# A change to a kernel

A Trainium2 kernel in raw Bass. Each change is traced through the code before it is run; then its result is given, and at the end why.

## The inputs

From the reference program:

~~~python
kernel_name = 'mk_recurrent_d1_jaxref_r8_971093'
_drawn_inputs = setup_inputs
def setup_inputs(seed: int=0):
    np.random.seed(seed)
    _w = jnp.asarray
    def _L0_attn_setup():
        import jax, jax.numpy as jnp
        import numpy as np
        B, C, D, H = (2, 256, 128, 16)
        HE = D // H
        key = jax.random.key(seed)
        k1, k2, k3, k4, k5 = jax.random.split(key, 5)
        s = 0.02
        return {'x': jax.random.normal(k1, (B, C, D), dtype=jnp.float32), 'Wqkv': jax.random.normal(k2, (HE, 3 * HE), dtype=jnp.float32) * s, 'bqkv': jax.random.normal(k3, (3 * HE,), dtype=jnp.float32) * s, 'Wr': jax.random.normal(k4, (D, D), dtype=jnp.float32) * s, 'br': jax.random.normal(k5, (D,), dtype=jnp.float32) * s}
    _L0_attn_in = _L0_attn_setup()
    def _L0_ffn_setup():
        import jax, jax.numpy as jnp
        import numpy as np
        FP8_MAX = 448.0
        key = jax.random.key(seed)
        k_x, k_w, k_b = jax.random.split(key, 3)
        B, S, IN, OUT = (4, 1024, 128, 128)
        x = jax.random.normal(k_x, (B, S, IN), dtype=jnp.float32)
        w_fp32 = jax.random.normal(k_w, (OUT, IN), dtype=jnp.float32)
        weight_fp8 = w_fp32.astype(jnp.float8_e4m3fn).astype(jnp.float32)
        bias = jax.random.normal(k_b, (OUT,), dtype=jnp.float32)
        input_scale = jnp.ones((1,), dtype=jnp.float32)
        weight_scale = jnp.ones((1,), dtype=jnp.float32)
        return {'x': x, 'weight_fp8': weight_fp8, 'bias': bias, 'input_scale': input_scale, 'weight_scale': weight_scale}
    _L0_ffn_in = _L0_ffn_setup()
    _d = {'L0_attn_x': _L0_attn_in['x'], 'L0_attn_Wqkv': _L0_attn_in['Wqkv'], 'L0_attn_bqkv': _L0_attn_in['bqkv'], 'L0_attn_Wr': _L0_attn_in['Wr'], 'L0_attn_br': _L0_attn_in['br'], 'L0_ffn_weight_fp8': _L0_ffn_in['weight_fp8'], 'L0_ffn_bias': _L0_ffn_in['bias'], 'L0_ffn_input_scale': _L0_ffn_in['input_scale'], 'L0_ffn_weight_scale': _L0_ffn_in['weight_scale']}
    _x0 = _d['L0_attn_x']
    _d['L0_attn_x'] = jax.random.normal(jax.random.fold_in(jax.random.key(seed), 1), (4, 1024, 128), dtype=_x0.dtype)
    del _x0
    return _d
def setup_inputs(seed=0):
    import zlib
    import numpy as np
    out = dict(_drawn_inputs(seed))
    spreads = {}
    factors = {'L0_attn_Wqkv': 8.0, 'L0_ffn_bias': 4.136}
    for name, (base, spread) in spreads.items():
        noise = np.random.default_rng([zlib.crc32(name.encode()), seed]).standard_normal(out[name].shape)
        drawn = base * np.exp(spread * noise) if base else spread * noise
        out[name] = jnp.asarray(drawn.astype(out[name].dtype))
    for name, factor in factors.items():
        out[name] = (out[name] * factor).astype(out[name].dtype)
    return out
~~~

## The kernel

This version passes the check below. Parts that the changes do not touch are left out, as marked.

~~~python
from contextlib import ExitStack
import numpy as np
import concourse.bass as bass
from concourse import mybir
F32 = mybir.dt.float32
BF16 = mybir.dt.bfloat16
FP8 = mybir.dt.float8e4
I32 = mybir.dt.int32
ALU = mybir.AluOpType
ACT = mybir.ActivationFunctionType
AX = mybir.AxisListType
P = 128
B, C, D, H = 4, 1024, 128, 16
HE = D // H
TOK = B * C
NBLK = TOK // P
CB = C // P
G = 4
NG = H // G
STEPS = B * NG
PT = 512
PB = PT // P
PIECES = TOK // PT
NP3 = 3
ROWS = NP3 * NP3 * HE
MROW = 96
VC = HE + 1
# ... lines 28 to 33 stand in the diff
    for half in (1, 0):
        blocks, rest = range(half * 4, half * 4 + 4), []
        for i in reversed(blocks):
            nk, first = i % 4, i - i % 4
# ... lines 38 to 50 left out
    for half in (1, 0):
# ... lines 52 to 59 left out
SU = score_units()
AU = attend_units()
# ... lines 62 to 74 left out
NMASK = len(MASKED)
RING = 10
SBANKS, STBANKS = 3, 3
LAG = 3
# ... lines 79 to 84 stand in the diff
    {0: ["fill v"], 1: ["read v"], 12: ["fill vt"], 13: ["read vt"], 16: ["fill suf"], 17: ["read suf"],
     20: ["fill ffn"], 21: ["read ffn"], 23: ["gate"]},
)
FINISH = (
# ... lines 89 to 93 left out
def step_order(parity):
# ... lines 95 to 103 left out
    for n in range(NAU):
# ... lines 105 to 112 left out
        for step, what, half in ((0, "rows", 0), (1, "rows", 1), (-1, "out", 0), (0, "out", 1)):
# ... lines 114 to 120 left out
        if n == AHALF1:
            order.append((2, "LOAD", 1))
        if n == NAU - 1:
            order.append((2, "LOAD", 0))
# ... lines 125 to 131 stand in the diff
def pieces_for(u):
# ... lines 133 to 138 stand in the diff
            if what in ("PREPARE", "FINISH"):
                p = u + (AHEAD if what == "PREPARE" else -AHEAD)
                if not isinstance(u, int) or 0 <= p < PIECES:
                    yield what, p, None, of
            else:
# ... lines 144 to 163 stand in the diff
        def sb(name, shape, dt=F32):
            return ctx.enter_context(nc.sbuf_tensor(name, shape, dt))
        def ps(name, shape, dt=F32):
            return ctx.enter_context(nc.psum_tensor(name, shape, dt))
# ... lines 168 to 171 left out
        split_dram = nc.dram_tensor("split_dram", (2, H, HE, NP3, NP3, TOK), BF16, kind="Internal").ap()
        x_all = sb("x_all", [P, NBLK, D])
        gate = sb("gate", [P, NBLK, D])
        v_all = sb("v_all", [P, NBLK, H, VC])
        num = sb("num", [P, NBLK, H, VC])
        q_op = sb("q_op", [P, 2, G, C], BF16)
        k_op = sb("k_op", [P, 2, G, C], BF16)
        v_op = sb("v_op", [P, 2, CB, G, 32])
        probs = sb("probs", [P, RING, PT])
        diag = sb("diag", [P, 2, 2, G, P])
        ident = sb("ident", [P, P])
        identb = sb("identb", [P, P], BF16)
        wrep = sb("wrep", [P, 3 * HE])
        wbd = sb("wbd", [P, 3, P])
        wbd_half = sb("wbd_half", [P, 3, P])
        bqk = sb("bqk", [P, 2])
# ... lines 188 to 190 left out
        wf_raw = sb("wf_raw", [P, D])
        wf_dq = sb("wf_dq", [P, D])
        wf_t = sb("wf_t", [P, D])
        bf_sb = sb("bf_sb", [P, D])
        isc = sb("isc", [P, 1])
        risc = sb("risc", [P, 1])
        wsc = sb("wsc", [P, 1])
        stats = sb("stats", [P, NBLK, 6])
        mean2 = sb("mean2", [P, NBLK])
        mean = sb("mean", [P, NBLK])
        dev = sb("dev", [P, NBLK])
        dev2 = sb("dev2", [P, NBLK])
        m2 = sb("m2", [P, NBLK])
        var = sb("var", [P, NBLK])
        vareps = sb("vareps", [P, NBLK])
        std = sb("std", [P, NBLK])
        rstd = sb("rstd", [P, NBLK])
        count_i = sb("count_i", [P, CB], I32)
        count = sb("count", [P, CB])
        xn = sb("xn", [P, PB, D])
        xn_t = sb("xn_t", [P, PT])
        qk_f = sb("qk_f", [P, 2, PT])
        qk_r = sb("qk_r", [P, 2, PT])
        qk_p = sb("qk_p", [P, 2, NP3, PT], BF16)
        v_p = sb("v_p", [P, PB, D])
        suf_t = sb("suf_t", [P, PT])
        carry = sb("carry", [P, PIECES + B])
        xs = sb("xs", [P, PT])
# ... lines 219 to 240 left out
        y2 = sb("y2", [P, PB, D])
        y3 = sb("y3", [P, PB, D])
        st_ps = ps("st_ps", [P, STBANKS, PT])
        s_ps = ps("s_ps", [P, SBANKS, PT])
# ... lines 245 to 260 stand in the diff
        block = ctx.enter_context(nc.Block())
        def wait_apart(engine, semaphore, value):
            engine.wait_ge(semaphore, value)
            engine.sem_inc(S["waited"], 1)
        def piece_block(p):
# ... lines 266 to 271 stand in the diff
            return 8 * (u % 2) + 4 * par
        def run(engine, do):
            def pair(u):
                for event in events(u):
# ... lines 276 to 287 left out
        def _(sp):
            x_v = x.rearrange("b (n p) d -> p (b n) d", p=P)
            sp.dma_start(x_all[:, 0:CB, :], x_v[:, 0:CB, :]).then_inc(S["x_loaded0"], 16)
            sp.dma_start(wrep[:, :], wqkv.rearrange("(a e) f -> a e f", a=1).to_broadcast([H, HE, 3 * HE]))\
                .then_inc(S["wrep_loaded"], 16)
            for b in range(1, B):
                sp.dma_start(x_all[:, CB * b:CB * (b + 1), :], x_v[:, CB * b:CB * (b + 1), :])\
                    .then_inc(S[f"x_loaded{b}"], 16)
            def store_split(p):
                tok = P * piece_block(p)
                for side in range(2):
                    wait_apart(sp, S["qk_low"], 2 * p + side + 1)
# ... lines 300 to 309 stand in the diff
                    wait_apart(sp, S["s_full"], NSU * (t + 1))
                tok, head = C * step_batch(u) + PT * half, step_head(u, par)
                done = S[f"upper_loaded{par}"] if half else S[f"lower_loaded{par}"]
                for side, op in enumerate((q_op, k_op)):
                    rows = split_dram[side, bass.ds(head, G), :, :, :, bass.ds(tok, PT)]
                    sp.dma_start(op[0:ROWS, par, :, half * PT:(half + 1) * PT],
                                 rows.rearrange("h f a b t -> (f a b) h t")).then_inc(done, 16)
            def load_rows(par, half, t):
                sp.wait_ge(S["rows_copied"], 2 * t + (1 if half else 2))
# ... lines 319 to 321 left out
            def store_out(p):
                wait_apart(sp, S["y3_done"], p + 1)
                sp.dma_start(out_v[:, bass.ds(piece_block(p), PB), :], y3[:, :, :]).then_inc(S["stored"], 16)
            def do(what, u, par, of):
                if what == "READ" and of[0] == "rows":
# ... lines 327 to 341 stand in the diff
        def _(act):
            for dst, src in (
                (bqk[:, 0:1], bqkv[0:HE].rearrange("(a e f) -> a e f", a=1, f=1).to_broadcast([H, HE, 1])),
                (bqk[:, 1:2], bqkv[HE:2 * HE].rearrange("(a e f) -> a e f", a=1, f=1).to_broadcast([H, HE, 1])),
                (bv[:, :], bqkv[2 * HE:].rearrange("(a b e) -> a b e", a=1, b=1).to_broadcast([P, H, HE])),
                (wr_sb[:, :], wr),
                (br_sb[:, :], br.rearrange("(a d) -> a d", a=1).to_broadcast([P, D])),
                (wf_raw[:, :], wffn),
                (bf_sb[:, :], bffn.rearrange("(a d) -> a d", a=1).to_broadcast([P, D])),
                (isc[:, :], iscale.rearrange("(a d) -> a d", a=1).to_broadcast([P, 1])),
# ... lines 352 to 362 stand in the diff
                    if later(p):
# ... lines 364 to 376 stand in the diff
                    act.activation(v_all[:, bass.ds(piece_block(p), PB), :, 0:HE],
                                   v_p[:, :, :].rearrange("p n (h e) -> p n h e", e=HE), ACT.Copy)\
                        .then_inc(S["v_copied"], 1)
                elif stage == "read suf":
# ... lines 381 to 384 left out
                elif stage == "read ffn":
# ... lines 386 to 388 left out
                    act.activation(th[:, :, :], z[:, :, :], ACT.Tanh, scale=0.5).then_inc(S["th_done"], 1)
# ... lines 390 to 407 left out
            def exps(n, t):
# ... lines 409 to 411 left out
                if later(t, back):
                    act.wait_ge(S["pv_done"], NPV * (t - back) + PV_OF[m] + 1)
                w = len(heads) * nq
                act.activation(probs[:, n % RING, 0:w], st_ps[:, n % STBANKS, 0:w], ACT.Exp, scale=SCALE)\
                    .then_inc(S["exp_done"], 1)
            def copy_sums(half, t):
                act.wait_ge(S["pv_done"], NPV * t + (NPV1 if half else NPV))
                if later(t):
                    act.wait_ge(S["sums_full"], 2 * t - (1 if half else 0))
                act.activation(sums_t[:, half, :], pv_ps[:, :], ACT.Copy).then_inc(S["sums_copied"], 1)
            def finish(stage, p):
                if stage == "read ot":
                    act.wait_ge(S["ot_full"], p + 1)
                    act.activation(o_t[:, :], mix_ps[:, :], ACT.Copy).then_inc(S["ot_copied"], 1)
            def do(what, u, par, of):
# ... lines 427 to 429 left out
                    diag_copy(of[0], 2 * u + par)
                elif what == "MAX":
                    weights0(of[0], par, 2 * u + par)
                elif what == "READ" and of[0] == "rows":
# ... lines 434 to 466 stand in the diff
                    quarters(times(wbd[:, 2, :], xn_t), "v_full")
                    return S["v_done"], n + 1
                if kind == "vt":
                    pe.wait_ge(S["v_done"], n + 1)
                    quarters(lambda to, i: pe.transpose(to, v_p[:, i, :], ident[:, :]), "vt_full")
                    return S["scanned"], n + 1
                if kind == "suf":
                    pe.wait_ge(S["scanned"], n + 1)
                    quarters(lambda to, i: pe.transpose(to, suf_t[:, P * i:P * (i + 1)], ident[:, :]), "suf_full")
                    return S["suf_done"], n + 1
                if kind == "ffn":
                    pe.wait_ge(S["xdq_done"], n + 1)
                    quarters(times(wf_t[:, :], x_dq), "ffn_full")
                    return S["z_done"], n + 1
                if kind == "ot":
                    pe.wait_ge(S["o_done"], n + 1)
                    quarters(lambda to, i: pe.transpose(to, o_p[:, i, :], ident[:, :]), "ot_full")
                    return S["ot_copied"], n + 1
                if kind == "y":
                    pe.wait_ge(S["ot_copied"], n + 1)
                    quarters(times(wr_sb[:, :], o_t), "y_full")
                    return S["y1_done"], n + 1
                if kind == "rows":
                    half = n
                    pe.wait_ge(S["low_ready"], 2 * t + (1 if half else 2))
                    for i in range(4):
                        mm = pe.transpose(mixb_ps[0:NP3 * G, P * i:P * (i + 1)], top_p[:, half, i, :, :],
                                          identb[:, :])
                    mm.then_inc(S["rows_full"], 1)
                    return S["rows_copied"], 2 * t + (1 if half else 2)
                half = n
                pe.wait_ge(S["sums_copied"], 2 * t + (1 if half else 2))
                quarters(lambda to, i: pe.transpose(to, sums_t[:, half, P * i:P * (i + 1)], ident[:, :]), "sums_full")
                return S["num_done"], 2 * t + (1 if half else 2)
            def scores(n, u, par):
# ... lines 502 to 515 left out
                for c, h in enumerate(heads):
                    mm = pe.matmul(s_ps[:, n % SBANKS, c * w:(c + 1) * w], q_op[0:MROW, par, h, P * i:P * (i + 1)],
                                   k_op[0:MROW, par, h, P * k0:P * (k0 + nk)], start=True, stop=True)
                mm.then_inc(S["s_full"], 1)
            def attend(n, u, par):
# ... lines 521 to 527 left out
                for c, h in enumerate(heads):
                    mm = pe.matmul(st_ps[:, n % STBANKS, c * nq:(c + 1) * nq],
                                   k_op[:, par, h, P * kb:P * (kb + 1)], q_op[:, par, h, q0:q0 + nq],
                                   start=True, stop=True)
                mm.then_inc(S["st_full"], 1)
            def values(m, u, par):
                t = 2 * u + par
                half, kb = PV[m]
                pe.wait_ge(S["exp_done"], NAU * t + PV_UNITS[m][-1] + 1)
                if PV_UNITS[m][-1] in MASKED:
                    pe.wait_ge(S["masked"], NMASK * t + MASKED.index(PV_UNITS[m][-1]) + 1)
                if m == 0:
                    pe.wait_ge(S["v_op_ready"], t + 1)
                if kb == 0 and not (half and not later(t)):
                    pe.wait_ge(S["sums_copied"], 2 * t + (0 if half else 1))
                for n in PV_UNITS[m]:
                    _, _, heads, q0, nq = AU[n]
                    for c, h in enumerate(heads):
                        mm = pe.matmul(pv_ps[32 * h:32 * (h + 1), q0 - half * PT:q0 - half * PT + nq],
# ... lines 547 to 553 stand in the diff
                        read[0] = (S["num_done"], 4 * u - 1)
                    attend(of[0], u, par)
                elif what == "PV":
                    values(of[0], u, par)
# ... lines 558 to 606 stand in the diff
                        dve.tensor_scalar(xn[:, i, :], x_all[:, bass.ds(blk + i, 1), :],
                                          mean[:, bass.ds(blk + i, 1)], rstd[:, bass.ds(blk + i, 1)],
# ... lines 609 to 619 stand in the diff
                        dve.wait_ge(S["v_copied"], p)
                    dve.tensor_tensor(v_p[:, :, :], mix_ps[:, :].rearrange("p (n d) -> p n d", n=PB),
                                      bv[:, :].rearrange("p (a d) -> p a d", a=1).to_broadcast([P, PB, D]), ALU.add)\
                        .then_inc(S["v_done"], 1)
                elif stage == "read vt":
                    dve.wait_ge(S["vt_full"], p + 1)
                    if later(p):
# ... lines 627 to 633 stand in the diff
                    dve.wait_ge(S["scanned"], p + 1)
                    dve.tensor_copy(carry[:, bass.ds(piece_carry(p) + 1, 1)],
                                    suf_t[:, 0:1]).then_inc(S["carry_done"], 1)
                elif stage == "scale":
                    dve.wait_ge(S["xt_copied"], p + 1)
                    if later(p):
                        dve.wait_ge(S["fine_done"], p)
                        dve.wait_ge(S["half_done"], p)
                    dve.tensor_scalar(xs[:, :], xn_t[:, :], risc[:, 0:1], None, ALU.mult).then_inc(S["xs_done"], 1)
                    dve.wait_ge(S["xs_done"], p + 1)
                    dve.tensor_scalar(xs_half[:, :], xs[:, :], 0.5, None, ALU.mult).then_inc(S["half_done"], 1)
                elif stage == "near":
                    if later(p):
                        wait_apart(dve, S["far_done"], p)
                        wait_apart(dve, S["xq_done"], p)
                    dve.tensor_scalar(x_fine[:, :], xs[:, :], FINE, -FINE, ALU.min, ALU.max, saturate=False)\
# ... lines 650 to 655 left out
                elif stage == "far":
                    wait_apart(dve, S["neg_done"], p + 1)
                    wait_apart(dve, S["pos_done"], p + 1)
                    dve.tensor_tensor(x_far[:, :], x_pos[:, :], x_neg[:, :], ALU.add).then_inc(S["far_done"], 1)
                    wait_apart(dve, S["far_done"], p + 1)
                    wait_apart(dve, S["fine_done"], p + 1)
                    dve.scalar_tensor_tensor(out=x_q[:, :], in0=x_far[:, :], scalar=2.0, in1=x_fine[:, :],
                                             op0=ALU.mult, op1=ALU.add).then_inc(S["xq_done"], 1)
                elif stage == "rescale":
# ... lines 665 to 667 left out
                    dve.tensor_scalar(x_dq[:, :], x_q[:, :], isc[:, 0:1], None, ALU.mult).then_inc(S["xdq_done"], 1)
                elif stage == "read ffn":
# ... lines 670 to 672 left out
                    dve.tensor_tensor(z[:, :, :], mix_ps[:, :].rearrange("p (n d) -> p n d", n=PB),
                                      bf_sb[:, :].rearrange("p (a d) -> p a d", a=1).to_broadcast([P, PB, D]),
                                      ALU.add).then_inc(S["z_done"], 1)
                elif stage == "gate":
                    dve.wait_ge(S["th_done"], p + 1)
                    dve.tensor_scalar(sig[:, :, :], th[:, :, :], 0.5, 0.5, ALU.mult, ALU.add)\
# ... lines 679 to 685 stand in the diff
                        .then_inc(S["den_inverted"], 1)
                elif stage == "read y":
                    dve.wait_ge(S["y_full"], p + 1)
                    if later(p):
                        dve.wait_ge(S["y2_done"], p)
                    dve.tensor_tensor(y1[:, :, :], mix_ps[:, :].rearrange("p (n d) -> p n d", n=PB),
                                      br_sb[:, :].rearrange("p (a d) -> p a d", a=1).to_broadcast([P, PB, D]),
                                      ALU.add).then_inc(S["y1_done"], 1)
# ... lines 694 to 731 left out
            def gather(half, u, par):
# ... lines 733 to 736 left out
                dve.wait_ge(S["suf_done"], pieces_for(u))
                if later(t):
                    dve.wait_ge(S["num_done"], n - 2)
                dve.tensor_tensor(scaled[:, half, :, :, :], mine,
                                  e0[:, par, half, :, :].rearrange("p i (h a) -> p i h a", a=1)
                                  .to_broadcast([P, 4, G, VC]), ALU.mult).then_inc(S["scaled_done"], 1)
                dve.wait_ge(S["sums_full"], n)
                dve.wait_ge(S["scaled_done"], n)
                dve.tensor_tensor(mine, scaled[:, half, :, :, :],
                                  mix_ps[:, :].rearrange("p (i h c) -> p i h c", i=4, h=G)[:, :, :, 0:VC],
                                  ALU.add).then_inc(S["num_done"], 1)
            def do(what, u, par, of):
                if what == "SU":
                    reduce(of[0], 2 * u + par)
                    if of[0] in DIAG_AFTER:
                        reduce_diag(DIAG_AFTER[of[0]], 2 * u + par)
                elif what == "MAX":
# ... lines 754 to 763 stand in the diff
            pool.memset(ident[:, :], 0.0).then_inc(S["pool_const"], 1)
            pool.wait_ge(S["pool_const"], 1)
            pool.affine_select(out=ident[:, :], in_=ident[:, :], compare_op=ALU.not_equal, fill=1.0, base=0,
# ... lines 767 to 779 stand in the diff
            for m in range(3):
                src = wrep[:, HE * m:HE * (m + 1)].rearrange("p (a f) -> p a f", a=1).to_broadcast([P, H, HE])
                pool.affine_select(out=wbd_half[:, m, :].rearrange("p (h f) -> p h f", h=H), in_=src,
                                   compare_op=ALU.is_ge, fill=0.0, base=0, pattern=[[-HE, H], [0, HE]],
# ... lines 784 to 799 stand in the diff
                        .then_inc(S["qk_mid"], 1)
                    if later(p):
                        pool.wait_ge(S["qk_low"], n - 2)
                    pool.tensor_tensor(qk_r[:, side, :], qk_f[:, side, :], qk_p[:, side, 0, :], ALU.subtract)\
                        .then_inc(S["qk_res"], 1)
                    pool.wait_ge(S["qk_mid"], n)
                    pool.wait_ge(S["qk_res"], n)
                    pool.tensor_tensor(qk_p[:, side, 2, :], qk_r[:, side, :], qk_p[:, side, 1, :], ALU.subtract)\
                        .then_inc(S["qk_low"], 1)
# ... lines 809 to 834 left out
            def mask_diag(k, t):
                wait_apart(pool, S["diag_copied"], NSD * t + 2 * k + 2)
                tile = diag[:, k % 2, :, :, :].rearrange("p i h k -> p (i h) k")
                pool.affine_select(out=tile, in_=tile, compare_op=ALU.is_gt, fill=0.0, base=0,
                                   pattern=[[0, 2 * G], [-1, P]], channel_multiplier=1)\
                    .then_inc(S["diag_masked"], 1)
            def load_v(u, par):
                t = 2 * u + par
# ... lines 843 to 849 stand in the diff
                    .then_inc(S["v_op_ready"], 1)
            def mask_exps(n, t):
                half, kb, heads, q0, nq = AU[n]
                wait_apart(pool, S["exp_done"], NAU * t + n + 1)
                tile = probs[:, n % RING, 0:len(heads) * nq].rearrange("p (h q) -> p h q", q=nq)[:, :, 0:P]
                pool.affine_select(out=tile, in_=tile, compare_op=ALU.is_gt, fill=0.0, base=0,
                                   pattern=[[0, len(heads)], [1, P]], channel_multiplier=-1)\
                    .then_inc(S["masked"], 1)
# ... lines 858 to 871 left out
def kernel(**inputs):
# ... lines 873 to 876 left out
    for name in _INS:
        a = np.ascontiguousarray(inputs[name])
        arrays[name] = a
        args.append(nc.dram_tensor(name, a.shape, mybir.dt.from_np(a.dtype), kind="ExternalInput").ap())
    args.append(nc.dram_tensor("out", (B, C, D), F32, kind="ExternalOutput").ap())
# ... lines 882 to 884 left out
~~~

## The check

Each version is built for the chip and then run in the instruction-level simulator with its race detector on. The run must end, and the outputs must be finite and agree with the reference within bounds. A version can fail by a data race, a semaphore race, a deadlock, NaN or inf, wrong values, a read of memory that it has not written, or a refusal by the build. The simulator fills memory that was never written with NaN and refuses most reads of bytes that still belong to an earlier tile.

## Change 1, to the kernel above

~~~diff
--- before.py
+++ after.py
@@ -28,6 +28,7 @@
 SCALE = float(1.0 / np.sqrt(np.float32(HE)))
 EPS = 1e-5
 FP8_MAX = 448.0
+TWO_ONES = float(np.array([0x3F803F80], np.uint32).view(np.float32)[0])
 FINE = 16.0
 def score_units():
     units = []
@@ -79,6 +80,7 @@
 LAG_MASKED = 4
 MASK_AFTER = {n: k for k, n in enumerate([n for n, u in enumerate(SU) if u[0]][1::2])}
 DIAG_AFTER = {min(n + 3, (HALF1 if n < HALF1 else NSU) - 1): k for n, k in MASK_AFTER.items()}
+LAST_FINISH = {35: ["divide"], 36: ["fill ot"], 37: ["read ot"], None: ["fill y", "read y"]}
 PREPARE = (
     {0: ["norm"], 2: ["fill xt"], 3: ["read xt"], 12: ["fill q"], 13: ["read q"], 15: ["fill k"],
      16: ["read k"], 18: ["split"], 20: ["scale"], 22: ["near"], 24: ["far"], 26: ["rescale"]},
@@ -125,7 +127,6 @@
     return order
 ORDER = [step_order(0), step_order(1)]
 assert [e[2:] for e in ORDER[1] if e[1] == "FILL"][-1] == ("out", 1)
-PREPARE_ALL = [stage for part in PREPARE for n in sorted(part) for stage in part[n]]
 FINISH_ALL = [stage for part in FINISH for n in sorted(part) for stage in part[n]]
 PAIRS = STEPS // 2
 AHEAD = PIECES // B
@@ -133,6 +134,8 @@
     return min(u + AHEAD, PIECES) if isinstance(u, int) else u + AHEAD
 def later(count, least=1):
     return not isinstance(count, int) or count >= least
+def later_than_loop(p):
+    return isinstance(p, int) and p >= PIECES - AHEAD
 def events(u):
     for par in range(2):
         for step, what, *of in ORDER[par]:
@@ -144,20 +147,39 @@
                 its = u + (par + step) // 2
                 if not isinstance(u, int) or 0 <= its < PAIRS:
                     yield what, its, (par + step) % 2, of
+            if isinstance(u, int) and u == PAIRS - 1 and par == 1 and what == "AU":
+                for stage in LAST_FINISH.get(of[0], ()):
+                    yield "FINISH", PIECES - AHEAD, None, [stage]
+FIRST = [("norm", 0), ("norm", 1), ("fill xt", 0), ("read xt", 0), ("fill xt", 1), ("read xt", 1)]
+for _p in range(AHEAD):
+    for _side in "qk":
+        FIRST += [(f"fill {_side}", _p), (f"read {_side}", _p)]
+    FIRST.append(("split", _p))
+SECOND = [("fill v", 0), ("read v", 0), ("scale", 0), ("near", 0), ("fill vt", 0), ("read vt", 0), ("far", 0),
+          ("rescale", 0), ("fill suf", 0), ("read suf", 0), ("fill ffn", 0), ("read ffn", 0), ("gate", 0)]
+THIRD = {1: ["fill v"], 2: ["read v"], 4: ["scale"], 6: ["near"], 8: ["fill vt"], 9: ["read vt"], 11: ["far"],
+         13: ["rescale"], 15: ["fill suf"], 16: ["read suf"], 18: ["fill ffn"], 19: ["read ffn"], 21: ["gate"]}
 def events_ahead():
-    for p in range(AHEAD):
-        for stage in PREPARE_ALL:
-            yield "PREPARE", p, None, [stage]
+    for stage, p in FIRST:
+        yield "PREPARE", p, None, [stage]
+    yield "SETUP", 1, None, ["statistics"]
+    yield "SETUP", 0, None, ["weights"]
+    for stage, p in SECOND:
+        yield "PREPARE", p, None, [stage]
     for step, what, *of in ORDER[1]:
         if step == 1:
             yield what, 0, 0, of
+            for stage in THIRD.get(of[0], ()) if what == "SU" else ():
+                yield "PREPARE", 1, None, [stage]
 def events_left():
     for step, what, *of in ORDER[0]:
         if step == -1:
+            if what == "FILL":
+                for stage in LAST_FINISH[None]:
+                    yield "FINISH", PIECES - AHEAD, None, [stage]
             yield what, PAIRS - 1, 1, of
-    for p in range(PIECES - AHEAD, PIECES):
-        for stage in FINISH_ALL:
-            yield "FINISH", p, None, [stage]
+    for stage in FINISH_ALL:
+        yield "FINISH", PIECES - 1, None, [stage]
 def program(nc, x, wqkv, bqkv, wr, br, wffn, bffn, iscale, wscale, out):
     ctx = ExitStack()
     with ctx:
@@ -245,16 +267,19 @@
         pv_ps = ps("pv_ps", [P, PT])
         mix_ps = ps("mix_ps", [P, PT])
         mixb_ps = mix_ps[:, :].bitcast(BF16)
+        def small_bank(kind, p):
+            ahead = isinstance(p, int) and p < AHEAD
+            return pv_ps if ahead and (kind == "k" or (kind == "xt" and p == 1)) else mix_ps
         for name in """waited x_loaded0 x_loaded1 x_loaded2 x_loaded3 weights_loaded wrep_loaded
                 stats_done mean_done norm_ready sqrt_done setup_dve
                 pool_const rows_set wbd_ready wf_scaled wf_full wf_ready
-                xn_ready xt_full xt_copied qk_full qk_hi qk_float qk_res qk_mid qk_low split_stored
+                rstd_ready weights_used xn_ready xt_full xt_copied qk_full qk_hi qk_float qk_res qk_mid qk_low split_stored
                 v_full v_done v_copied vt_full scanned carry_done suf_full suf_done
                 xs_done half_done fine_done pos_done neg_done far_done xq_done xdq_done
                 ffn_full z_done th_done sig_done gate_done
                 upper_loaded0 upper_loaded1 lower_loaded0 lower_loaded1 s_full diag_copied diag_masked diag_reduced s_reduced
                 top_ready e0_ready hi_ready res_ready mid_ready low_ready rows_full rows_copied rows_loaded
-                v_op_ready st_full exp_done masked pv_done sums_copied sums_full scaled_done num_done
+                v_op_zero v_op_ready st_full exp_done masked pv_done sums_copied sums_full scaled_done num_done
                 den_inverted o_done ot_full ot_copied y_full y1_done y2_done y3_done stored""".split():
             sem(name)
         S = sems
@@ -266,6 +291,10 @@
             return 8 * (p // 2) + 4 * (1 - p % 2)
         def piece_carry(p):
             return p + p // 2
+        def parts(p):
+            if isinstance(p, int) and p == 1:
+                return probs[:, 0:NP3, :].bitcast(BF16).rearrange("p c (s t) -> p s c t", s=2)
+            return qk_p[:, :, :, :]
         def step_batch(u):
             return u // 2
         def step_head(u, par):
@@ -300,10 +329,10 @@
                     for c in range(NP3):
                         rows = split_dram[0, :, :, :, c, bass.ds(tok, PT)] if side == 0 else \
                             split_dram[1, :, :, c, :, bass.ds(tok, PT)]
-                        sp.dma_start(rows.rearrange("h f c t -> (h f) c t"), qk_p[:, side, :, :])\
+                        sp.dma_start(rows.rearrange("h f c t -> (h f) c t"), parts(p)[:, side, :, :])\
                             .then_inc(S["split_stored"], 16)
             def load_operands(half, u, par):
-                wait_apart(sp, S["split_stored"], 16 * 2 * NP3 * pieces_for(u))
+                wait_apart(sp, S["split_stored"], 16 * 2 * NP3 * (pieces_for(u) if later(u) or par or not half else 1))
                 if later(u):
                     t = 2 * (u - 1) + par
                     wait_apart(sp, S["st_full"], NAU * t + (AHALF1 if half else NAU))
@@ -327,15 +356,17 @@
                     load_rows(par, of[1], 2 * u + par)
                 elif what == "PREPARE" and of[0] == "split":
                     store_split(u)
-                    if isinstance(u, int) and u == AHEAD - 1:
-                        for par in range(2):
-                            for half in (1, 0):
-                                load_operands(half, 0, par)
+                    if isinstance(u, int) and u == 0:
+                        load_operands(1, 0, 0)
+                    elif isinstance(u, int) and u == 1:
+                        load_operands(0, 0, 0)
+                        load_operands(1, 0, 1)
+                        load_operands(0, 0, 1)
                 elif what == "FINISH" and of[0] == "read y":
                     store_out(u)
                 elif what == "LOAD":
                     load_operands(of[0], u, par)
-            sp.wait_ge(S["pool_const"], 4)
+            sp.wait_ge(S["rows_set"], 3)
             run(sp, do)
             sp.wait_ge(S["stored"], 16 * PIECES)
         @block.scalar
@@ -352,11 +383,10 @@
                 (wsc[:, :], wscale.rearrange("(a d) -> a d", a=1).to_broadcast([P, 1])),
             ):
                 act.dma_start(dst, src).then_inc(S["weights_loaded"], 16)
-            act.wait_ge(S["norm_ready"], 1)
-            act.activation(std[:, :], vareps[:, :], ACT.Sqrt).then_inc(S["sqrt_done"], 1)
-            act.wait_ge(S["wf_full"], 1)
-            act.activation(wf_t[:, :], mix_ps[:, 0:P], ACT.Copy).then_inc(S["wf_ready"], 1)
-            act.wait_ge(S["weights_loaded"], 144)
+            def statistics(c):
+                act.wait_ge(S["norm_ready"], c + 1)
+                blocks = slice(0, CB) if c == 0 else slice(CB, NBLK)
+                act.activation(std[:, blocks], vareps[:, blocks], ACT.Sqrt).then_inc(S["sqrt_done"], 1)
             def prepare(stage, p):
                 if stage == "read xt":
                     act.wait_ge(S["xt_full"], p + 1)
@@ -364,13 +394,13 @@
                         act.wait_ge(S["v_full"], p)
                         act.wait_ge(S["scanned"], p)
                         act.wait_ge(S["xs_done"], p)
-                    act.activation(xn_t[:, :], mix_ps[:, :], ACT.Copy).then_inc(S["xt_copied"], 1)
+                    act.activation(xn_t[:, :], small_bank("xt", p)[:, :], ACT.Copy).then_inc(S["xt_copied"], 1)
                 elif stage in ("read q", "read k"):
                     side = int(stage == "read k")
                     act.wait_ge(S["qk_full"], 2 * p + side + 1)
-                    if later(p):
+                    if later(p, AHEAD):
                         act.wait_ge(S["split_stored"], 16 * 2 * NP3 * p)
-                    act.activation(qk_p[:, side, 0, :], mix_ps[:, :], ACT.Identity,
+                    act.activation(parts(p)[:, side, 0, :], small_bank("qk"[side], p)[:, :], ACT.Identity,
                                    bias=bqk[:, side:side + 1]).then_inc(S["qk_hi"], 1)
                 elif stage == "read v":
                     act.wait_ge(S["v_done"], p + 1)
@@ -434,33 +464,38 @@
                     rows_copy(of[1], 2 * u + par)
                 elif what == "SUMS":
                     copy_sums(of[0], 2 * u + par)
+                elif what == "SETUP" and of[0] == "statistics":
+                    statistics(u)
+                elif what == "SETUP":
+                    act.wait_ge(S["wf_full"], 1)
+                    act.activation(wf_t[:, :], mix_ps[:, 0:P], ACT.Copy).then_inc(S["wf_ready"], 1)
                 elif what == "PREPARE":
                     prepare(of[0], u)
                 elif what == "FINISH":
                     finish(of[0], u)
+            statistics(0)
+            act.wait_ge(S["weights_loaded"], 144)
             run(act, do)
         @block.tensor
         def _(pe):
-            pe.wait_ge(S["pool_const"], 4)
-            pe.wait_ge(S["wf_scaled"], 1)
-            pe.transpose(mix_ps[:, 0:P], wf_dq[:, :], ident[:, :]).then_inc(S["wf_full"], 1)
+            pe.wait_ge(S["pool_const"], 3)
             pe.wait_ge(S["wbd_ready"], 6)
-            pe.wait_ge(S["wf_ready"], 1)
-            def quarters(product, done):
+            def quarters(product, done, bank=mix_ps):
                 for i in range(PB):
-                    mm = product(mix_ps[:, P * i:P * (i + 1)], i)
+                    mm = product(bank[:, P * i:P * (i + 1)], i)
                 mm.then_inc(S[done], 1)
             def times(w, operand):
                 return lambda to, i: pe.matmul(to, operand[:, P * i:P * (i + 1)], w, start=True, stop=True)
             def fill(kind, n, t=None):
                 if kind == "xt":
                     pe.wait_ge(S["xn_ready"], PB * n + PB)
-                    quarters(lambda to, i: pe.transpose(to, xn[:, i, :], ident[:, :]), "xt_full")
+                    quarters(lambda to, i: pe.transpose(to, xn[:, i, :], ident[:, :]), "xt_full",
+                             small_bank(kind, n))
                     return S["xt_copied"], n + 1
                 if kind in ("q", "k"):
                     side = int(kind == "k")
                     pe.wait_ge(S["xt_copied"], n + 1)
-                    pe.matmul(mix_ps[:, :], wbd[:, side, :], xn_t[:, :], start=True, stop=True)\
+                    pe.matmul(small_bank(kind, n)[:, :], wbd[:, side, :], xn_t[:, :], start=True, stop=True)\
                         .then_inc(S["qk_full"], 1)
                     return S["qk_float"], 2 * n + side + 1
                 if kind == "v":
@@ -547,7 +582,18 @@
                                        v_op[:, par, kb, h, :], probs[:, n % RING, c * nq:(c + 1) * nq],
                                        start=(kb == 0), stop=(kb == 4 * half + 3), skip_group_check=True)
                 mm.then_inc(S["pv_done"], 1)
-            read = [(S["wf_ready"], 1)]
+            read = [None]
+            def refill(kind, n, t=None):
+                if isinstance(n, int) and small_bank(kind, n) is pv_ps:
+                    if kind == "k" and n == 0:
+                        pe.wait_ge(S["xt_copied"], 2)
+                    elif kind == "k":
+                        pe.wait_ge(S["qk_float"], 2)
+                    fill(kind, n, t)
+                    return
+                if read[0]:
+                    pe.wait_ge(*read[0])
+                read[0] = fill(kind, n, t)
             def do(what, u, par, of):
                 if what == "AU":
                     if of[0] == 0 and par == 0 and later(u):
@@ -558,49 +604,59 @@
                 elif what == "SU":
                     scores(of[0], u, par)
                 elif what == "FILL":
+                    refill(of[0], of[1], 2 * u + par)
+                elif what in ("PREPARE", "FINISH") and of[0].startswith("fill"):
+                    refill(of[0].split()[1], u)
+                elif what == "SETUP" and of[0] == "weights":
                     pe.wait_ge(*read[0])
-                    read[0] = fill(of[0], of[1], 2 * u + par)
-                elif what in ("PREPARE", "FINISH") and of[0].startswith("fill"):
-                    pe.wait_ge(*read[0])
-                    read[0] = fill(of[0].split()[1], u)
+                    pe.wait_ge(S["wf_scaled"], 1)
+                    pe.transpose(mix_ps[:, 0:P], wf_dq[:, :], ident[:, :]).then_inc(S["wf_full"], 1)
+                    read[0] = S["wf_ready"], 1
             run(pe, do)
         @block.vector
         def _(dve):
+            dve.memset(k_op[64:128, :, :, :].bitcast(F32), 0.0).then_inc(S["rows_set"], 1)
             dve.memset(v_all[:, :, :, HE:VC], 1.0).then_inc(S["setup_dve"], 1)
             dve.memset(carry[:, :], 0.0).then_inc(S["setup_dve"], 1)
             dve.memset(tops[:, :, :, :, :], 0.0).then_inc(S["setup_dve"], 1)
-            dve.memset(v_op[:, :, :, :, :], 0.0).then_inc(S["setup_dve"], 1)
-            for n in range(NBLK):
-                if n % CB == 0:
-                    dve.wait_ge(S[f"x_loaded{n // CB}"], 16)
-                dve.bn_stats(stats[:, n, :], x_all[:, n, :]).then_inc(S["stats_done"], 1)
-            dve.wait_ge(S["stats_done"], NBLK)
-            dve.tensor_tensor(mean2[:, :], stats[:, :, 1], stats[:, :, 4], ALU.add).then_inc(S["mean_done"], 1)
-            dve.tensor_tensor(dev[:, :], stats[:, :, 1], stats[:, :, 4], ALU.subtract).then_inc(S["mean_done"], 1)
-            dve.tensor_tensor(m2[:, :], stats[:, :, 2], stats[:, :, 5], ALU.add).then_inc(S["mean_done"], 1)
-            dve.wait_ge(S["mean_done"], 3)
-            dve.tensor_scalar(mean[:, :], mean2[:, :], 0.5, None, ALU.mult).then_inc(S["mean_done"], 1)
-            dve.tensor_tensor(dev2[:, :], dev[:, :], dev[:, :], ALU.mult).then_inc(S["mean_done"], 1)
-            dve.wait_ge(S["mean_done"], 5)
-            dve.scalar_tensor_tensor(out=var[:, :], in0=dev2[:, :], scalar=D / 4.0, in1=m2[:, :], op0=ALU.mult,
-                                     op1=ALU.add).then_inc(S["mean_done"], 1)
-            dve.wait_ge(S["mean_done"], 6)
-            dve.tensor_scalar(vareps[:, :], var[:, :], 1.0 / D, EPS, ALU.mult, ALU.add).then_inc(S["norm_ready"], 1)
-            dve.wait_ge(S["sqrt_done"], 1)
-            dve.reciprocal(rstd[:, :], std[:, :]).then_inc(S["mean_done"], 1)
-            dve.wait_ge(S["weights_loaded"], 144)
-            dve.tensor_scalar(wf_dq[:, :], wf_raw[:, :], wsc[:, 0:1], None, ALU.mult).then_inc(S["wf_scaled"], 1)
-            dve.reciprocal(risc[:, :], isc[:, :]).then_inc(S["mean_done"], 1)
-            dve.wait_ge(S["pool_const"], 5)
-            dve.tensor_copy(count[:, :], count_i[:, :]).then_inc(S["mean_done"], 1)
-            dve.wait_ge(S["mean_done"], 9)
-            for b in range(B):
-                dve.tensor_copy(num[:, CB * b:CB * (b + 1), :, HE],
-                                count[:, :].rearrange("p (n a) -> p n a", a=1).to_broadcast([P, CB, H]))\
-                    .then_inc(S["setup_dve"], 1)
+            def statistics(c):
+                first, end = (0, CB) if c == 0 else (CB, NBLK)
+                for n in range(first, end):
+                    if n % CB == 0:
+                        dve.wait_ge(S[f"x_loaded{n // CB}"], 16)
+                    dve.bn_stats(stats[:, n, :], x_all[:, n, :]).then_inc(S["stats_done"], 1)
+                dve.wait_ge(S["stats_done"], end)
+                b = slice(first, end)
+                dve.tensor_tensor(mean2[:, b], stats[:, b, 1], stats[:, b, 4], ALU.add).then_inc(S["mean_done"], 1)
+                dve.tensor_tensor(dev[:, b], stats[:, b, 1], stats[:, b, 4], ALU.subtract)\
+                    .then_inc(S["mean_done"], 1)
+                dve.tensor_tensor(m2[:, b], stats[:, b, 2], stats[:, b, 5], ALU.add).then_inc(S["mean_done"], 1)
+                dve.wait_ge(S["mean_done"], 6 * c + 3)
+                dve.tensor_scalar(mean[:, b], mean2[:, b], 0.5, None, ALU.mult).then_inc(S["mean_done"], 1)
+                dve.tensor_tensor(dev2[:, b], dev[:, b], dev[:, b], ALU.mult).then_inc(S["mean_done"], 1)
+                dve.wait_ge(S["mean_done"], 6 * c + 5)
+                dve.scalar_tensor_tensor(out=var[:, b], in0=dev2[:, b], scalar=D / 4.0, in1=m2[:, b],
+                                         op0=ALU.mult, op1=ALU.add).then_inc(S["mean_done"], 1)
+                dve.wait_ge(S["mean_done"], 6 * c + 6)
+                dve.tensor_scalar(vareps[:, b], var[:, b], 1.0 / D, EPS, ALU.mult, ALU.add)\
+                    .then_inc(S["norm_ready"], 1)
+                dve.wait_ge(S["sqrt_done"], c + 1)
+                dve.reciprocal(rstd[:, b], std[:, b]).then_inc(S["rstd_ready"], 1)
+            def weights():
+                dve.tensor_scalar(wf_dq[:, :], wf_raw[:, :], wsc[:, 0:1], None, ALU.mult)\
+                    .then_inc(S["wf_scaled"], 1)
+                dve.reciprocal(risc[:, :], isc[:, :]).then_inc(S["weights_used"], 1)
+                dve.wait_ge(S["pool_const"], 4)
+                dve.tensor_copy(count[:, :], count_i[:, :]).then_inc(S["weights_used"], 1)
+                dve.wait_ge(S["weights_used"], 2)
+                for b in range(B):
+                    dve.tensor_copy(num[:, CB * b:CB * (b + 1), :, HE],
+                                    count[:, :].rearrange("p (n a) -> p n a", a=1).to_broadcast([P, CB, H]))\
+                        .then_inc(S["setup_dve"], 1)
             def prepare(stage, p):
                 if stage == "norm":
                     blk = piece_block(p)
+                    dve.wait_ge(S["rstd_ready"], 2 if later(p, AHEAD) else 1)
                     if later(p):
                         dve.wait_ge(S["xt_full"], p)
                     for i in range(PB):
@@ -609,11 +665,20 @@
                                           ALU.subtract, ALU.mult).then_inc(S["xn_ready"], 1)
                 elif stage in ("read q", "read k"):
                     side = int(stage == "read k")
-                    if later(p):
-                        dve.wait_ge(S["qk_res"], 2 * p)
+                    n = 2 * p + side + 1
+                    if later(p):
+                        dve.wait_ge(S["qk_res"], n - 2)
                     dve.wait_ge(S["qk_hi"], 2 * p + side + 1)
-                    dve.tensor_scalar(qk_f[:, side, :], mix_ps[:, :], bqk[:, side:side + 1], None, ALU.add)\
+                    dve.tensor_scalar(qk_f[:, side, :], small_bank("qk"[side], p)[:, :], bqk[:, side:side + 1], None, ALU.add)\
                         .then_inc(S["qk_float"], 1)
+                    if not later(p, AHEAD):
+                        dve.wait_ge(S["qk_float"], n)
+                        dve.tensor_tensor(parts(p)[:, side, 1, :], qk_f[:, side, :], parts(p)[:, side, 0, :],
+                                          ALU.subtract).then_inc(S["qk_mid"], 1)
+                        if later(p):
+                            dve.wait_ge(S["qk_low"], n - 2)
+                        dve.tensor_tensor(qk_r[:, side, :], qk_f[:, side, :], parts(p)[:, side, 0, :],
+                                          ALU.subtract).then_inc(S["qk_res"], 1)
                 elif stage == "read v":
                     dve.wait_ge(S["v_full"], p + 1)
                     if later(p):
@@ -627,7 +692,7 @@
                         dve.wait_ge(S["suf_full"], p)
                         dve.wait_ge(S["carry_done"], p)
                     else:
-                        dve.wait_ge(S["setup_dve"], 4 + B)
+                        dve.wait_ge(S["setup_dve"], 3 + B)
                     dve.tensor_tensor_scan(suf_t[:, ::-1], mix_ps[:, ::-1], xn_t[:, :],
                                            carry[:, bass.ds(piece_carry(p), 1)], ALU.add, ALU.bypass)\
                         .then_inc(S["scanned"], 1)
@@ -679,7 +744,7 @@
                         .then_inc(S["sig_done"], 1)
             def finish(stage, p):
                 if stage == "divide":
-                    dve.wait_ge(S["num_done"], min(4 * (p + AHEAD), 2 * STEPS) if isinstance(p, int) else 4 * (p + AHEAD))
+                    dve.wait_ge(S["num_done"], 4 * (p + AHEAD) if not later_than_loop(p) else 2 * STEPS - (PIECES - 1 - p))
                     if later(p):
                         dve.wait_ge(S["o_done"], p)
                     dve.reciprocal(rden[:, :, :], num[:, bass.ds(piece_block(p), PB), :, HE])\
@@ -754,10 +819,16 @@
                     maxima(of[0], 2 * u + par)
                 elif what == "READ" and of[0] == "out":
                     gather(of[1], u, par)
+                elif what == "SETUP" and of[0] == "statistics":
+                    statistics(u)
+                elif what == "SETUP":
+                    weights()
                 elif what == "PREPARE":
                     prepare(of[0], u)
                 elif what == "FINISH":
                     finish(of[0], u)
+            statistics(0)
+            dve.wait_ge(S["weights_loaded"], 144)
             run(dve, do)
         @block.gpsimd
         def _(pool):
@@ -767,13 +838,6 @@
                                pattern=[[-1, P]], channel_multiplier=1).then_inc(S["pool_const"], 1)
             pool.wait_ge(S["pool_const"], 2)
             pool.tensor_copy(identb[:, :], ident[:, :]).then_inc(S["pool_const"], 1)
-            pool.wait_ge(S["pool_const"], 3)
-            pool.memset(q_op[64:128, :, :, :].bitcast(F32), 0.0).then_inc(S["rows_set"], 1)
-            pool.wait_ge(S["rows_set"], 1)
-            pool.memset(k_op[64:128, :, :, :].bitcast(F32), 0.0).then_inc(S["rows_set"], 1)
-            pool.wait_ge(S["rows_set"], 2)
-            pool.memset(k_op[MROW:MROW + NP3, :, :, :], 1.0).then_inc(S["pool_const"], 1)
-            pool.wait_ge(S["pool_const"], 4)
             pool.iota(count_i[:, :], pattern=[[-P, CB]], base=C, channel_multiplier=-1)\
                 .then_inc(S["pool_const"], 1)
             pool.wait_ge(S["wrep_loaded"], 16)
@@ -784,16 +848,26 @@
                                    channel_multiplier=1).then_inc(S["wbd_ready"], 1)
             pool.wait_ge(S["wbd_ready"], 3)
             for m in range(3):
-                last = pool.affine_select(out=wbd[:, m, :].rearrange("p (h f) -> p h f", h=H),
-                                          in_=wbd_half[:, m, :].rearrange("p (h f) -> p h f", h=H),
-                                          compare_op=ALU.is_ge, fill=0.0, base=HE - 1,
-                                          pattern=[[HE, H], [0, HE]], channel_multiplier=-1)
-                last.then_inc(S["wbd_ready"], 1)
-            pool.wait_ge(S["weights_loaded"], 144)
+                pool.affine_select(out=wbd[:, m, :].rearrange("p (h f) -> p h f", h=H),
+                                   in_=wbd_half[:, m, :].rearrange("p (h f) -> p h f", h=H),
+                                   compare_op=ALU.is_ge, fill=0.0, base=HE - 1,
+                                   pattern=[[HE, H], [0, HE]], channel_multiplier=-1).then_inc(S["wbd_ready"], 1)
+            pool.wait_ge(S["wbd_ready"], 6)
+            pool.memset(q_op[64:128, :, :, :].bitcast(F32), 0.0).then_inc(S["rows_set"], 1)
+            pool.wait_ge(S["rows_set"], 2)
+            pool.memset(k_op[MROW:MROW + NP3, :, :, :].bitcast(F32), TWO_ONES).then_inc(S["rows_set"], 1)
+            pool.wait_ge(S["rows_set"], 3)
+            pool.wait_ge(S["wbd_ready"], 6)
             def prepare(stage, p):
                 if stage in ("read q", "read k"):
                     side = int(stage == "read k")
                     n = 2 * p + side + 1
+                    if not later(p, AHEAD):
+                        pool.wait_ge(S["qk_mid"], n)
+                        pool.wait_ge(S["qk_res"], n)
+                        pool.tensor_tensor(parts(p)[:, side, 2, :], qk_r[:, side, :], parts(p)[:, side, 1, :],
+                                           ALU.subtract).then_inc(S["qk_low"], 1)
+                        return
                     pool.wait_ge(S["qk_float"], n)
                     pool.wait_ge(S["qk_hi"], n)
                     pool.tensor_tensor(qk_p[:, side, 1, :], qk_f[:, side, :], qk_p[:, side, 0, :], ALU.subtract)\
@@ -843,7 +917,9 @@
                 if later(t, 2):
                     pool.wait_ge(S["pv_done"], NPV * (t - 1))
                 elif t == 0:
-                    pool.wait_ge(S["setup_dve"], 4)
+                    pool.memset(v_op[:, :, :, :, :], 0.0).then_inc(S["v_op_zero"], 1)
+                    pool.wait_ge(S["v_op_zero"], 1)
+                    pool.wait_ge(S["setup_dve"], 1)
                 pool.wait_ge(S["v_copied"], pieces_for(u))
                 pool.tensor_copy(v_op[:, par, :, :, 0:VC],
                                  v_all[:, bass.ds(CB * step_batch(u), CB), bass.ds(step_head(u, par), G), :])\
~~~

### Trace

1. The hunks, in order.
 - Constants: `TWO_ONES` and `LAST_FINISH` are new, and `PREPARE_ALL` goes.
 - Helpers: `later_than_loop` is new. `events` yields piece 6's finish stages at AU 35, 36 and 37.
 - `FIRST`, `SECOND` and `THIRD` replace the piece-by-piece `events_ahead`. `events_left` puts piece 6's y stages before the FILL.
 - `small_bank` puts k of pieces 0 and 1, and xt of piece 1, into `pv_ps`. New semaphores are `rstd_ready`, `weights_used` and `v_op_zero`.
 - `parts(1)` aliases `probs[:, 0:3, :]`.
 - SP: loads are issued after split 0 and split 1, and the start wait is `rows_set` 3.
 - ACT: `statistics(c)`, bank choice, and `split_stored` waits only from piece 2.
 - PE: `refill`, the weights transpose as a SETUP event, and start wait `pool_const` 3.
 - DVE: memset of `k_op`, statistics in two parts, `weights()`, split arithmetic for early pieces, `setup_dve` 3+B, and a new divide count.
 - Pool: memsets moved, iota now fourth on `pool_const`, only the low part for early pieces, and the `v_op` memset.

2. Row constants. DVE adds 1 to `rows_set`, and Pool adds 1 after the `q_op` memset. `pool.wait_ge(S["rows_set"], 2)` therefore needs both. The memset of `k_op[96:99]` makes 3, and SP waits for 3 before any load into `q_op` or `k_op`. The word 0x3F803F80 holds two bf16 ones, and rows of 1024 bf16 are even. This order is closed by the wait for 2.

3. `pool_const`. The memset, select, identb copy and iota give 1, 2, 3, 4. PE waits 3 and `weights()` waits 4 for `count_i`. The Trainium skill's GPSIMD page says consecutive Pool instructions are no barrier between cores. An instruction completes only when all eight cores signal, however, and each core takes its shares in order, so iota's increment cannot stand in for the copy's. The counts agree.

4. Statistics. Each `c` adds six to `mean_done`: the waits are 3, 5, 6 and then 9, 11, 12. `vareps` waits for all six, ACT waits `norm_ready` c+1, and `rstd` waits `sqrt_done` c+1. `norm` of pieces 0 and 1 touches blocks 4 to 7 and 0 to 3, all inside `0:CB`. `rstd_ready` 1 covers them, mean included through the chain.

5. Is `probs` free as piece 1's split buffer? Its shape is 3 slots of 512 fp32, or 3 × 2 × 512 bf16, matching `[P,2,3,512]`. The lower load of step 0 is issued only after `split_stored` reaches 16*2*3*2 = 192, so both pieces have been stored by then. The wait lines of `attend` are left out, so the order to the first exp is not seen in print. The suspicion stays unproved either way.

6. The first trips of `FIRST`, by engine.
 - DVE: `norm` 0 brings `xn_ready` to 4. `norm` 1 waits `xt_full` 1.
 - PE: `fill xt` 0 passes `xn_ready` 4 and writes `mix_ps`, so `xt_full` = 1 and `read[0]` = (`xt_copied`, 1).
 - DVE: `norm` 1 proceeds, and `xn_ready` = 8.
 - ACT: `read xt` 0 takes `xt_full` 1, copies into `xn_t`, and `xt_copied` = 1.
 - PE: `fill xt` 1 goes to `pv_ps` through the first arm of `refill`, where kind xt has no extra wait. `xt_full` = 2.
 So far everything moves.

7. ACT's next event is ("read xt", 1). It waits `xt_full` 2, which is met. The unchanged line `if later(p):` follows, and `later(1)` is true. ACT then executes `act.wait_ge(S["v_full"], p)`, `act.wait_ge(S["scanned"], p)` and `act.wait_ge(S["xs_done"], p)` with p = 1. Who brings `v_full` to 1? Only PE's `quarters(times(wbd[:, 2, :], xn_t), "v_full")` does, in `fill v` of piece 0. That is the first entry of `SECOND`, after all of `FIRST`.

8. Can PE reach it? PE's next event is `fill q` 0: `read[0]` (`xt_copied`, 1) is met, and it raises `qk_full` to 1. Then comes `fill k` 0, whose bank is `pv_ps`, so `refill` runs `pe.wait_ge(S["xt_copied"], 2)`. The second increment of `xt_copied` comes from ACT's copy for piece 1, which sits behind the wait in step 7. ACT waits for PE's `fill v` 0, and PE waits for ACT's `read xt` 1. The ring is closed, with `v_full` at 0 and `xt_copied` at 1.

9. Does another path break the ring? ACT could not even serve `read q` 0, since it is behind `read xt` 1. `scanned` and `xs_done` are also raised by DVE only in `SECOND`: DVE stands in `read q` 0 at `qk_hi` 1, which ACT owes. Three separate waits are thus unsatisfiable. The old order ran all of piece 0's stages before `read xt` 1, so the waits were met there.

10. Is there a second `xn_t` that would make the waits stale rather than needed? `xn_t = sb("xn_t", [P, PT])` is single, and `fill q`, `fill v`, `scale` and the scan operand all name it whole. The waits guard real reads of piece 0, so the early copy would conflict with them anyway.

11. Remaining places, briefly. `setup_dve` 1 is the `v_all` memset, first in DVE's FIFO, and 3+B counts three memsets and four copies. The `v_op` memset is followed by its own wait. Divide of piece 6 waits 32 − 1 = 31, the upper half of step 15; its place against the gather lies in left-out lines. None of these is reached before the stop.

12. Weighing. The ring in steps 7 and 8 is certain on every schedule and comes in the prologue, after a handful of ordered accesses. No unordered access was found before it. The `probs` alias and the late finish are only possible concerns and come later. The forecast is that ACT, PE and DVE stop for ever before the first k projection.

Verdict before the run: it deadlocks (chance of passing: 3 in 100).

### Result

The version deadlocked.

~~~text
DeadlockException: Deadlock detected!
simulate(): machine quiescent with 11 timeline(s) still parked — deadlock:
  Core 0: ACT waits for PE, PE waits for ACT.
  The program has branches, so an instruction said to be still to come may never run.
  Core 0: ACT is stuck at I-492 (EventSemaphore, just before kernel.py:397): v_full (Sem130) is 0 and must be >= 1. PE I-2475 (Matmult, kernel.py:488) would add 1, but comes 11 instructions after I-2460, where PE is stuck; 4 more instructions would add to it.
  Core 0: PE is stuck at I-2460 (EventSemaphore, just before kernel.py:498): xt_copied (Sem122) is 1 and must be >= 2. ACT I-493 (Activation, kernel.py:397) would add 1, but comes 1 instruction after I-492, where ACT is stuck; 3 more instructions would add to it.
  Core 0: DVE is stuck at I-6115 (TensorScalarPtr, kernel.py:672): qk_hi (Sem124) is 0 and must be >= 1. ACT I-495 (Activation, kernel.py:403) would add 1, but comes 2 instructions after I-492, where ACT is stuck; 9 more instructions would add to it.
  Core 0: SP is stuck at I-59 (EventSemaphore, j
~~~

## Trying a fix

Steps 7 to 9 found it: ACT needs `v_full` 1 but reads 0, PE needs `xt_copied` 2 but reads 1, and DVE lacks `qk_hi` 1. Step 10 explains why dropping waits alone fails. Piece 1 needs its own transposed buffer; an idle `probs` slot costs no SBUF.

~~~diff
--- before.py
+++ after.py
@@ -296,4 +296,6 @@
                 return probs[:, 0:NP3, :].bitcast(BF16).rearrange("p c (s t) -> p s c t", s=2)
             return qk_p[:, :, :, :]
+        def xt_of(p):
+            return probs[:, NP3, :] if isinstance(p, int) and p == 1 else xn_t[:, :]
         def step_batch(u):
             return u // 2
@@ -391,9 +393,9 @@
                 if stage == "read xt":
                     act.wait_ge(S["xt_full"], p + 1)
-                    if later(p):
+                    if later(p, AHEAD):
                         act.wait_ge(S["v_full"], p)
                         act.wait_ge(S["scanned"], p)
                         act.wait_ge(S["xs_done"], p)
-                    act.activation(xn_t[:, :], small_bank("xt", p)[:, :], ACT.Copy).then_inc(S["xt_copied"], 1)
+                    act.activation(xt_of(p), small_bank("xt", p)[:, :], ACT.Copy).then_inc(S["xt_copied"], 1)
                 elif stage in ("read q", "read k"):
                     side = int(stage == "read k")
@@ -496,9 +498,9 @@
                     side = int(kind == "k")
                     pe.wait_ge(S["xt_copied"], n + 1)
-                    pe.matmul(small_bank(kind, n)[:, :], wbd[:, side, :], xn_t[:, :], start=True, stop=True)\
+                    pe.matmul(small_bank(kind, n)[:, :], wbd[:, side, :], xt_of(n), start=True, stop=True)\
                         .then_inc(S["qk_full"], 1)
                     return S["qk_float"], 2 * n + side + 1
                 if kind == "v":
-                    quarters(times(wbd[:, 2, :], xn_t), "v_full")
+                    quarters(times(wbd[:, 2, :], xt_of(n)), "v_full")
                     return S["v_done"], n + 1
                 if kind == "vt":
@@ -705,5 +707,5 @@
                         dve.wait_ge(S["fine_done"], p)
                         dve.wait_ge(S["half_done"], p)
-                    dve.tensor_scalar(xs[:, :], xn_t[:, :], risc[:, 0:1], None, ALU.mult).then_inc(S["xs_done"], 1)
+                    dve.tensor_scalar(xs[:, :], xt_of(p), risc[:, 0:1], None, ALU.mult).then_inc(S["xs_done"], 1)
                     dve.wait_ge(S["xs_done"], p + 1)
                     dve.tensor_scalar(xs_half[:, :], xs[:, :], 0.5, None, ALU.mult).then_inc(S["half_done"], 1)
~~~

ACT copies piece 1 into `probs` slot 3 without waiting for piece 0's consumers, so `xt_copied` reaches 2 and PE moves on. Slots 0 to 2 stay with `parts(1)`. Slot 3's readers finish in `THIRD`, before the first exponentials. The scan's bypassed operand may stay `xn_t`, and piece 2 keeps its waits. The risk is a later fault that the deadlock hid, in left-out order lines such as the piece 6 divide. Chance of passing: 80 in 100.

The patched version passed the check.

The run confirms that the deadlock is gone and that the outputs agree; the patched version was not run on a chip. The patch cures the fault: piece 1's early copy stays, with a buffer of its own, and no overlap of the change is given up. The claim that slot 3's readers finish before the first exponentials rests partly on left-out wait lines. The patch has no hunk for the scan, and none is needed, since `ALU.bypass` ignores that operand's values.

## Why change 1 failed

Each engine works through its own stream, so a wait is met only if the increment it needs does not lie behind it in the cycle of streams. This follows from the code and the message. The Trainium skill's overview page gives engines separate streams synchronised only by semaphores, so a chip would hang too (not run).

The waits under `if later(p):` in "read xt" also stand in the passing kernel. There `PREPARE_ALL` ran every stage of piece 0 before ("read xt", 1), so the waits could be met.

The trace in hindsight. Steps 6 to 8 decided it, and step 9 also placed DVE rightly.

Step 11 is false in "first in DVE's FIFO": the first DVE instruction is the `k_op[64:128]` memset, which raises `rows_set`. The `v_all` memset is second, though it gives the first `setup_dve` increment. Its closing sentence, "None of these is reached before the stop", holds for the waits it names but not for DVE's memsets, which have run before DVE stands in `read q` 0.

Steps 5 and 11 left the `probs` alias and the divide order open on left-out lines. The patched version keeps both and passed the simulator; the failing run never reached them, and the chip is not settled by that.

To carry over. When a prologue is reordered so that a later piece's copy into a single buffer precedes the earlier piece's readers, check each engine's new order against the old reuse waits. If an awaited increment now depends, directly or through another engine, on the instruction that waits for it, give the later piece its own buffer or move its copy back behind those readers. Dropping the wait alone lets the copy overwrite data that is still to be read.
